# A change to a kernel

A Trainium2 kernel in Tile for eight cores. Each change is traced through the code before it is run; then its result is given, and at the end why.

## The reference

~~~python
import numpy as np
import jax
import jax.numpy as jnp
def _softmax(x, axis=-1):
    return jax.nn.softmax(x, axis=axis)
def _gelu(x):
    return jax.nn.gelu(x, approximate=True)
def _silu(x):
    return jax.nn.silu(x)
def _sigmoid(x):
    return jax.nn.sigmoid(x)
def _layernorm(x, axis=-1, eps=1e-05):
    m = jnp.mean(x, axis=axis, keepdims=True)
    v = jnp.var(x, axis=axis, keepdims=True)
    return (x - m) / jnp.sqrt(v + eps)
def _scatter_add(tgt, idx, src, axis=0):
    return tgt.at[idx].add(src)
def _segment_sum(src, seg, n):
    return jax.ops.segment_sum(src, seg, n)
kernel_name = 'mk_xattn_seq_d1_seqx_r4_30b351'
def setup_float32(seed: int=0):
    np.random.seed(seed)
    _w = jnp.asarray
    def _rec_inputs():
        import jax
        import jax.numpy as jnp
        _rk = jax.random.key(0)
        x = -0.0001233 + 1 * jax.random.normal(jax.random.fold_in(_rk, 1), (128, 128, 320), jnp.float32)
        _lenS = 128 - jax.random.randint(jax.random.fold_in(_rk, 7), (128,), 0, max(1, 128 // 4) + 1, jnp.int32)
        _lenS2 = 128 - jax.random.randint(jax.random.fold_in(_rk, 8), (128,), 0, max(1, 128 // 4) + 1, jnp.int32)
        _ctx_2048P = jax.random.normal(jax.random.fold_in(_rk, 11), (128, 16, 512), jnp.float32)
        _ctx_2048c = jax.random.dirichlet(jax.random.fold_in(_rk, 511), 0.3 * jnp.ones((16,), jnp.float32), (128, 128))
        _ctx_2048t = jnp.einsum('bsk,bkd->bsd', _ctx_2048c, _ctx_2048P)
        _ctx_2048t = _ctx_2048t * jax.lax.rsqrt(jnp.mean(jnp.square(_ctx_2048t)) + 1e-12) * 0.953939
        ctx_2048 = 0.00266749 + 0.998873 * (_ctx_2048t + 0.3 * jax.random.normal(jax.random.fold_in(_rk, 611), (128, 128, 512), jnp.float32))
        return (x, ctx_2048)
    x, ctx_2048 = _rec_inputs()
    def _L0_xattn_setup():
        import jax, jax.numpy as jnp
        import numpy as np
        B, S, C = (2, 1024, 320)
        CA = 512
        HEADS = 20
        HD = C // HEADS
        N_TXT, N_OBJ, N_OTH, N_IP = (77, 4, 4, 16)
        SCALE_OBJ = SCALE_OTH = SCALE_IP = 1.0
        RESCALE = 1.0
        def _heads(x):
            b, l, _ = x.shape
            return x.reshape(b, l, HEADS, HD).transpose(0, 2, 1, 3)
        def _merge(x):
            b, h, l, d = x.shape
            return x.transpose(0, 2, 1, 3).reshape(b, l, h * d)
        def _sdpa(q, k, v):
            scale = 1.0 / np.sqrt(HD).astype(np.float32)
            s = jnp.einsum('bhqd,bhkd->bhqk', q, k) * scale
            p = jax.nn.softmax(s, axis=-1)
            return jnp.einsum('bhqk,bhkd->bhqd', p, v)
        key = jax.random.key(0)
        ks = jax.random.split(key, 16)
        g = lambda k, shp, fan: jax.random.normal(k, shp, jnp.float32) / np.sqrt(fan).astype(np.float32)
        return {'hidden_states': jax.random.normal(ks[0], (B, S, C), jnp.float32), 'encoder_hidden_states': jax.random.normal(ks[1], (B, N_TXT + N_OBJ + N_OTH + N_IP, CA), jnp.float32), 'to_q_w': g(ks[2], (C, C), C), 'to_k_w': g(ks[3], (CA, C), CA), 'to_v_w': g(ks[4], (CA, C), CA), 'to_k_object_w': g(ks[5], (CA, C), CA), 'to_v_object_w': g(ks[6], (CA, C), CA), 'to_k_others_w': g(ks[7], (CA, C), CA), 'to_v_others_w': g(ks[8], (CA, C), CA), 'to_k_ip_w': g(ks[9], (CA, C), CA), 'to_v_ip_w': g(ks[10], (CA, C), CA), 'to_out_w': g(ks[11], (C, C), C), 'to_out_b': jnp.zeros((C,), jnp.float32)}
    _L0_xattn_all = _L0_xattn_setup()
    _L0_xattn_in = {k: v for k, v in _L0_xattn_all.items() if k in ('to_q_w', 'to_k_w', 'to_v_w', 'to_k_object_w', 'to_v_object_w', 'to_k_others_w', 'to_v_others_w', 'to_k_ip_w', 'to_v_ip_w', 'to_out_w', 'to_out_b')}
    del _L0_xattn_all
    return {'x': x, 'ctx_2048': ctx_2048, 'L0_xattn_to_q_w': _L0_xattn_in['to_q_w'], 'L0_xattn_to_k_w': _L0_xattn_in['to_k_w'], 'L0_xattn_to_v_w': _L0_xattn_in['to_v_w'], 'L0_xattn_to_k_object_w': _L0_xattn_in['to_k_object_w'], 'L0_xattn_to_v_object_w': _L0_xattn_in['to_v_object_w'], 'L0_xattn_to_k_others_w': _L0_xattn_in['to_k_others_w'], 'L0_xattn_to_v_others_w': _L0_xattn_in['to_v_others_w'], 'L0_xattn_to_k_ip_w': _L0_xattn_in['to_k_ip_w'], 'L0_xattn_to_v_ip_w': _L0_xattn_in['to_v_ip_w'], 'L0_xattn_to_out_w': _L0_xattn_in['to_out_w'], 'L0_xattn_to_out_b': _L0_xattn_in['to_out_b']}
def reference_float32(x, ctx_2048, L0_xattn_to_q_w, L0_xattn_to_k_w, L0_xattn_to_v_w, L0_xattn_to_k_object_w, L0_xattn_to_v_object_w, L0_xattn_to_k_others_w, L0_xattn_to_v_others_w, L0_xattn_to_k_ip_w, L0_xattn_to_v_ip_w, L0_xattn_to_out_w, L0_xattn_to_out_b):
    import jax
    import jax.numpy as jnp
    def _L0_xattn_ref(hidden_states, encoder_hidden_states, to_q_w, to_k_w, to_v_w, to_k_object_w, to_v_object_w, to_k_others_w, to_v_others_w, to_k_ip_w, to_v_ip_w, to_out_w, to_out_b):
        import jax, jax.numpy as jnp
        import numpy as np
        B, S, C = (2, 1024, 320)
        CA = 512
        HEADS = 20
        HD = C // HEADS
        N_TXT, N_OBJ, N_OTH, N_IP = (77, 4, 4, 16)
        SCALE_OBJ = SCALE_OTH = SCALE_IP = 1.0
        RESCALE = 1.0
        def _heads(x):
            b, l, _ = x.shape
            return x.reshape(b, l, HEADS, HD).transpose(0, 2, 1, 3)
        def _merge(x):
            b, h, l, d = x.shape
            return x.transpose(0, 2, 1, 3).reshape(b, l, h * d)
        def _sdpa(q, k, v):
            scale = 1.0 / np.sqrt(HD).astype(np.float32)
            s = jnp.einsum('bhqd,bhkd->bhqk', q, k) * scale
            p = jax.nn.softmax(s, axis=-1)
            return jnp.einsum('bhqk,bhkd->bhqd', p, v)
        residual = hidden_states
        end = N_TXT
        ehs_txt = encoder_hidden_states[:, :end]
        ehs_obj = encoder_hidden_states[:, end:end + N_OBJ]
        ehs_oth = encoder_hidden_states[:, end + N_OBJ:end + N_OBJ + N_OTH]
        ehs_ip = encoder_hidden_states[:, end + N_OBJ + N_OTH:]
        q = _heads(hidden_states @ to_q_w)
        h_txt = _sdpa(q, _heads(ehs_txt @ to_k_w), _heads(ehs_txt @ to_v_w))
        h_obj = _sdpa(q, _heads(ehs_obj @ to_k_object_w), _heads(ehs_obj @ to_v_object_w))
        h_oth = _sdpa(q, _heads(ehs_oth @ to_k_others_w), _heads(ehs_oth @ to_v_others_w))
        h_ip = _sdpa(q, _heads(ehs_ip @ to_k_ip_w), _heads(ehs_ip @ to_v_ip_w))
        out = _merge(h_txt) + SCALE_OBJ * _merge(h_obj) + SCALE_OTH * _merge(h_oth) + SCALE_IP * _merge(h_ip)
        out = out @ to_out_w + to_out_b
        out = (out + residual) / RESCALE
        return out
    x = _L0_xattn_ref(x, ctx_2048, L0_xattn_to_q_w, L0_xattn_to_k_w, L0_xattn_to_v_w, L0_xattn_to_k_object_w, L0_xattn_to_v_object_w, L0_xattn_to_k_others_w, L0_xattn_to_v_others_w, L0_xattn_to_k_ip_w, L0_xattn_to_v_ip_w, L0_xattn_to_out_w, L0_xattn_to_out_b)
    return x
_drawn_inputs = setup_float32
def setup_float32(seed=0):
    import zlib
    import numpy as np
    out = dict(_drawn_inputs(seed))
    spreads = {'L0_xattn_to_out_b': (0.0, 0.1)}
    factors = {}
    for name, (base, spread) in spreads.items():
        noise = np.random.default_rng([zlib.crc32(name.encode()), seed]).standard_normal(out[name].shape)
        drawn = base * np.exp(spread * noise) if base else spread * noise
        out[name] = jnp.asarray(drawn.astype(out[name].dtype))
    for name, factor in factors.items():
        out[name] = (out[name] * factor).astype(out[name].dtype)
    return out
def setup_inputs():
    return {k: jnp.asarray(v).astype(jnp.bfloat16) for k, v in setup_float32(0).items()}
def reference(**inputs):
    out = reference_float32(**{k: v.astype(jnp.float32) for k, v in inputs.items()})
    return jax.tree.map(lambda v: v.astype(jnp.bfloat16), out)
~~~

## The kernel

This version passes the check below.

~~~python
import contextlib
import itertools
from concourse import mybir, bass
from concourse.libnrt import get_dma_mask_from_physical, logical_to_physical_core_id, PhysicalAddress
from concourse.masks import make_identity
P = 128
BF = mybir.dt.bfloat16
F32 = mybir.dt.float32
AF = mybir.ActivationFunctionType
ALU = mybir.AluOpType
AX = mybir.AxisListType
NB, S, C, CA, H, D = 16, 128, 320, 512, 20, 16
SEGS = [(0, 0, 77, 0), (3, 85, 128, 77)]
NK = 120
PFX = "L0_xattn_to_"
WK = ["k_w", "k_object_w", "k_others_w", "k_ip_w"]
WV = ["v_w", "v_object_w", "v_others_w", "v_ip_w"]
NCHUNK = 8
PER = NB // NCHUNK
NLAND = 4
SEND = 17
BIG = 2.0 ** 90
PE_SUM, PE_RES = 6, 7
SPLIT = 5
TR, OP, LATE, EARLY = 13, 15, 8, 2
PTB = (3, 3, 3)
MANUAL = {mybir.EngineType.SP, mybir.EngineType.Pool}
def input_shard_spec():
    return {}
def kernel(tc, ins, outs):
    nc = tc.nc
    x, ctx = ins["x"], ins["ctx_2048"]
    out = outs[0]
    ov = out.rearrange("b q c -> q b c")
    w = {k[len(PFX):]: v for k, v in ins.items() if k.startswith(PFX)}
    NG = NB // 4
    keep = contextlib.ExitStack()
    const = keep.enter_context(tc.sbuf_pool(name="const", bufs=1))
    ps = keep.enter_context(tc.psum_pool(name="ps", bufs=2))
    with (
        keep,
        contextlib.ExitStack() as fast,
    ):
        big = fast.enter_context(tc.sbuf_pool(name="big", bufs=1))
        work = fast.enter_context(tc.sbuf_pool(name="work", bufs=2))
        wq = const.tile([P, 6, C], BF, name="wq")
        wkv = [const.tile([P, 4, 2 * C], BF, name=f"wkv{s}") for s in range(4)]
        wo = const.tile([P, 3, C], BF, name="wo")
        bias = const.tile([P, C], BF, name="bias")
        xTs = [big.tile([P, 5, 256], BF, name=f"xT{g}") for g in range(NG)]
        cTs = [big.tile([P, 4, 512], BF, name=f"cT{g}") for g in range(NG)]
        vaug = [big.tile([P, 4, 4, H, D + 1], BF, name=f"vaug{i}") for i in range(2)]
        st = [big.tile([P, 4, H, D + 1], BF, name=f"st{i}") for i in range(2)]
        wide = lambda j: PER * C + 2 * (j % NLAND == NLAND - 1)
        mine = [big.tile([P, wide(j)], BF, name=f"mine{j}") for j in range(NCHUNK)]
        land = [big.tile([P, 7, wide(j)], BF, name=f"land{j}") for j in range(NLAND)]
        ident = const.tile([P, P], BF, name="ident")
        mk = const.tile([P, 4], F32, name="mk")
        me = const.tile([P, 1], F32, name="me")
        mo = const.tile([P, 1], F32, name="mo")
        rsum = const.tile([P, 4 * H], F32, name="rsum")
        esum = const.tile([P, NB, 3], F32, name="esum")
        ones = const.tile([P, 1], BF, name="ones")
        spsum = ps.tile([P, 2, 512], F32, name="s", tag="s")
        pid = nc.sync.partition_id()
        def load_xT(g):
            src = x[bass.ds(pid * NB + 4 * g, 4)].rearrange("b (i t) c -> (b i) (t c)", t=2)
            nc.sync.dma_start_transpose(out=xTs[g][:], in_=src)
        def load_cT(g):
            nc.sync.dma_start_transpose(out=cTs[g][:], in_=ctx[bass.ds(pid * NB + 4 * g, 4)].rearrange("b s c -> (b s) c"))
        def load_xn(g):
            xn = work.tile([P, 4, C], BF, name="xn")
            nc.sync.dma_start(out=xn[:], in_=x[bass.ds(pid * NB + 4 * g, 4)].rearrange("b q c -> q b c"))
            return xn
        def load_k(eng, s):
            eng.dma_start(out=wkv[s][:, :, 0:C], in_=w[WK[s]].rearrange("(k p) c -> p k c", p=P))
        def load_v(eng, s):
            eng.dma_start(out=wkv[s][:, :, C:2 * C], in_=w[WV[s]].rearrange("(k p) c -> p k c", p=P))
        qw, ow = w["q_w"], w["out_w"]
        nc.scalar.dma_start(out=wq[:, 0:2, :], in_=qw[0:256].rearrange("(k p) c -> p k c", p=P))
        nc.scalar.dma_start(out=wq[0:64, 2, :], in_=qw[256:320])
        nc.scalar.dma_start(out=wq[64:128, 3, :], in_=qw[0:64])
        nc.scalar.dma_start(out=wq[:, 4:6, :], in_=qw[64:320].rearrange("(k p) c -> p k c", p=P))
        load_k(nc.scalar, 0)
        load_xT(0)
        cs = const.tile([NB, 8, CA], BF, name="cs")
        nc.sync.dma_start(out=cs[:], in_=ctx[bass.ds(pid * NB, NB), 77:85, :])
        load_cT(0)
        for i in (3, 1, 2):
            load_k(nc.sync, i)
        for i in (0, 3, 1, 2):
            load_v(nc.sync, i)
        load_xT(1)
        junk = const.tile([P, 512], BF, name="junk")
        nc.gpsimd.memset(junk[:], 0.0)
        nc.vector.memset(wq[64:128, 2, :], 0.0)
        nc.vector.memset(wq[0:64, 3, :], 0.0)
        nc.gpsimd.memset(mk[:], 1.0)
        nc.gpsimd.memset(rsum[:], 0.0)
        nc.gpsimd.memset(ones[:], 1.0)
        nc.gpsimd.memset(land[-1][:, :, PER * C:], 0.0)
        nc.gpsimd.memset(mine[-1][:, PER * C:], 0.0)
        nc.gpsimd.affine_select(out=mk[:], in_=mk[:], pattern=[[-32, 4]], compare_op=ALU.is_ge, fill=0.0, base=0, channel_multiplier=1)
        nc.gpsimd.affine_select(out=mk[:], in_=mk[:], pattern=[[32, 4]], compare_op=ALU.is_ge, fill=0.0, base=15, channel_multiplier=-1)
        nc.vector.tensor_reduce(out=me[:], in_=mk[:], axis=AX.X, op=ALU.add)
        nc.vector.tensor_scalar(mo[:], me[:], -1.0, 1.0, ALU.mult, ALU.add)
        make_identity(nc, ident[:])
        nc.vector.memset(vaug[0][:], 0.0)
        nc.vector.memset(st[0][:, :, :, D:D + 1], 1.0)
        nc.vector.memset(st[1][:, :, :, D:D + 1], 1.0)
        nc.gpsimd.memset(vaug[1][:], 0.0)
        def misc(shape, dt=F32):
            return ps.tile(shape, dt, name="m", tag="m")
        def proj(g, zs):
            xT, cT = xTs[g], cTs[g]
            if g not in res:
                q = work.tile([P, 5, 256], BF, name="q")
                ke = work.tile([P, 5, 256], BF, name="ke")
                ko = work.tile([P, 5, 256], BF, name="ko")
                kr = work.tile([P, 3, 512], BF, name="kr")
                res[g] = (q, ke, ko, vaug[g % 2], kr)
            q, ke, ko, va, kr = res[g]
            s1 = st[g % 2]
            nz = len(zs)
            nb, z0 = 2 * nz, zs[0]
            bsl = slice(z0, 4, 3 - nz)
            zsl = slice(z0, z0 + nz)
            csl = slice(128 * z0, 128 * (z0 + nz))
            def keys(t, row, a=0, b=NK):
                if isinstance(row, int):
                    return t[:, row, 0:256].rearrange("p (z s) -> p z s", z=2)[:, zsl, a:b]
                return t[:, row, 0:256].rearrange("p n (z s) -> p n z s", z=2)[:, :, zsl, a:b]
            ks = {0: [(0, 0), (1, 1), (2, 2)], 1: [(3, 2), (4, 3), (5, 4)]}
            cv = cT[:].rearrange("p k (b s) -> p k b s", b=4)
            xv = xT[:].rearrange("p k (b i) -> p k b i", b=4)
            def kvproj(col):
                pk = misc([P, nb, 128])
                for s, a, b, o in SEGS:
                    for k in range(4):
                        nc.tensor.matmul(pk[:, :, o:o + b - a], lhsT=wkv[s][:, k, col:col + 128], rhs=cv[:, k, bsl, a:b],
                                         start=k == 0, stop=k == 3)
                return pk
            def kvhalf(pk, i, col):
                for s, a, b, o in SEGS:
                    for k in range(4):
                        for n in range(2):
                            nc.tensor.matmul(pk[64 * n:64 * n + 64, i, :, o:o + b - a], lhsT=wkv[s][:, k, col:col + 64],
                                             rhs=cv[:, k, 2 * n + z0:2 * n + z0 + nz, a:b], start=k == 0, stop=k == 3)
            for m in range(2):
                pq = misc([P, 2, nb, 64])
                for par in range(2):
                    for n, (kw, kx) in enumerate(ks[par]):
                        nc.tensor.matmul(pq[:, par], lhsT=wq[:, kw, m * 128:m * 128 + 128], rhs=xv[:, kx, bsl, :], start=n == 0, stop=n == 2)
                qv = q[:, 2 * m:2 * m + 2, csl].rearrange("p n (b i t) -> p t (n b) i", b=nz, t=2) if nz == 2 else \
                    q[:, 2 * m:2 * m + 2, csl].rearrange("p n (i t) -> p t n i", t=2)
                nc.scalar.copy(qv, pq[:])
                yield
            pq = misc([P, 2, nz, 64])
            for par in range(2):
                for n, (kw, kx) in enumerate(ks[par]):
                    for h in range(2):
                        nc.tensor.matmul(pq[64 * h:64 * h + 64, par], lhsT=wq[:, kw, 256:320],
                                         rhs=xv[:, kx, 2 * h + z0:2 * h + z0 + nz, :], start=n == 0, stop=n == 2)
            nc.scalar.copy(q[:, 4, csl].rearrange("p (b i t) -> p t b i", b=nz, t=2), pq[:])
            yield
            for m in range(2):
                pk = kvproj(128 * m)
                pv_ = pk[:, :, 0:NK].rearrange("p (n b) s -> p n b s", n=2)
                nc.scalar.activation(keys(ke, slice(2 * m, 2 * m + 2)), pv_, AF.Copy, scale=me[:])
                nc.vector.tensor_scalar(keys(ko, slice(2 * m, 2 * m + 2)), pv_, mo[:], None, ALU.mult)
                for dst, src in ((ke, kes), (ko, kos)):
                    nc.gpsimd.tensor_copy(keys(dst, slice(2 * m, 2 * m + 2), NK, P), src[:, m, g, :, zsl, :])
                yield
            pk = misc([P, 2, nz, 128])
            kvhalf(pk, 0, 256)
            kvhalf(pk, 1, C)
            nc.scalar.activation(keys(ke, 4), pk[:, 0, :, 0:NK], AF.Copy, scale=me[:])
            nc.vector.tensor_scalar(keys(ko, 4), pk[:, 0, :, 0:NK], mo[:], None, ALU.mult)
            for dst, src in ((ke, kes), (ko, kos)):
                for n in range(2):
                    rr = slice(64 * n, 64 * n + 64)
                    nc.gpsimd.tensor_copy(keys(dst, 4, NK, P)[rr], src[rr, 2, g, n, zsl, :])
            nc.scalar.copy(keys(kr, 0), pk[:, 1, :, 0:NK])
            yield
            for m in range(2):
                pk = kvproj(384 + 128 * m)
                nc.scalar.copy(kr[:, 1 + m, :].rearrange("p (n z s) -> p n z s", n=2, z=2)[:, :, zsl, 0:NK],
                               pk[:, :, 0:NK].rearrange("p (n b) s -> p n b s", n=2))
                yield
            for z in zs:
                tv = misc([P, 5, 128], BF)
                nc.tensor.transpose(tv[0:NK, 0], kr[:, 0, z * 128:z * 128 + NK], ident[:])
                for n in range(2):
                    c0 = (2 * n + z) * 128
                    for m in range(2):
                        nc.tensor.transpose(tv[0:NK, 1 + 2 * n + m], kr[:, 1 + m, c0:c0 + NK], ident[:])
                nc.vector.tensor_copy(s1[0:NK, z:4:2, 0:4, 0:D], tv[0:NK, 0].rearrange("p (b h d) -> p b h d", b=2, d=D))
                nc.vector.tensor_copy(s1[0:NK, z:4:2, 4:H, 0:D], tv[0:NK, 1:5].rearrange("p (b m) (h d) -> p b (m h) d", b=2, d=D))
                if z == zs[-1]:
                    if zs[0] == 0:
                        for s in (1, 2):
                            nc.sync.dma_start(out=vaug[g % 2][NK + 4 * (s - 1):NK + 4 * s, :, s],
                                              in_=vdram[:, :, :].rearrange("(s t b) h d -> s t b h d", s=2, t=4)[s - 1, :, 4 * g:4 * g + 4])
                    for s, a, b, o in SEGS:
                        nc.sync.dma_start(out=va[o:o + b - a, bsl, s], in_=s1[o:o + b - a, bsl])
                yield
        kes = const.tile([P, 3, NG, 2, 2, 8], BF, name="kes")
        kos = const.tile([P, 3, NG, 2, 2, 8], BF, name="kos")
        vsp = const.tile([P, H, D + 1], BF, name="vsp")
        vdram = nc.dram_tensor("vdram", [P, H, D + 1], BF)
        def specials():
            csT = const.tile([P, 4, P], BF, name="csT")
            tc_ = misc([P, 4, 8, NB], BF)
            for k in range(4):
                for t in range(8):
                    nc.tensor.transpose(tc_[:, k, t], cs[:, t, 128 * k:128 * k + 128], ident[0:NB, 0:NB])
            nc.vector.tensor_copy(csT[:], tc_[:].rearrange("p k t b -> p k (t b)"))
            yield
            pk = misc([P, 3, 8, NB])
            for m in range(3):
                for i in range(2):
                    for k in range(4):
                        for n in ((0,) if m < 2 else (0, 1)):
                            rr = slice(0, 128) if m < 2 else slice(64 * n, 64 * n + 64)
                            nc.tensor.matmul(pk[rr, m, 4 * i:4 * i + 4], lhsT=wkv[1 + i][:, k, 128 * m:min(128 * m + 128, C)],
                                             rhs=csT[:, k, 64 * i:64 * i + 64], start=k == 0, stop=k == 3)
            for dst, msk in ((kes, me), (kos, mo)):
                nc.vector.tensor_scalar(dst[:].rearrange("p m g n z s -> p m (g n z) s"), pk[:].rearrange("p m s b -> p m b s"), msk[:], None, ALU.mult)
            yield
            pw = misc([P, C])
            for k in range(4):
                for i in range(2):
                    nc.tensor.matmul(pw[64 * i:64 * i + 64], lhsT=csT[:, k, 64 * i:64 * i + 64], rhs=wkv[1 + i][:, k, C:2 * C],
                                     start=k == 0, stop=k == 3)
            nc.vector.memset(vsp[:, :, D:D + 1], 1.0)
            nc.vector.tensor_copy(vsp[:, :, 0:D], pw[:].rearrange("p (h d) -> p h d", d=D))
            nc.sync.dma_start(out=vdram[:, :, :], in_=vsp[:])
            yield
        res, pts, xbs, ots, ons, tps = {}, {}, {}, {}, {}, {}
        def s_unit(t, u):
            g, p, n = t // 4, t // 2, t % 2
            z = p % 2
            b = z + 2 * n
            q, ke, ko, va, _ = res[g]
            if u == 1:
                return
            us = (2,) if u == 2 else (0, 1)
            w_ = 256 if u == 2 else 512
            sps = {v: ps.tile([P, 2, 512], F32, name="s", tag="s") for v in us}
            c0 = z * 128
            for m in ((2,) if u == 2 else (0, 1)):
                for e, kk in enumerate((ke, ko)):
                    for v in us:
                        for i in range(2):
                            r = 2 * (n if u == 2 else v) + i
                            rr = slice(32 * r, 32 * r + 32)
                            row = 4 if u == 2 else 2 * m + n
                            cc0 = (2 * (m % 2) + e) * 128
                            nc.tensor.matmul(sps[v][:, i, cc0:cc0 + 128], lhsT=kk[rr, row, c0:c0 + 128],
                                             rhs=q[rr, row, c0:c0 + 128], start=True, stop=True, tile_position=(32 * r, 0))
            for v in us:
                pt = work.tile([P, 2, w_], BF, name=f"pt{v}", bufs=PTB[v])
                nc.scalar.activation(pt[:], sps[v][:, :, 0:w_], AF.Exp, scale=0.25, accum_out=esum[:, t, v:v + 1])
                pts[t, v] = pt
        def pv(t, gi):
            g, p, n = t // 4, t // 2, t % 2
            b = p % 2 + 2 * n
            va = res[g][3]
            if gi == 0:
                ons[p, n] = (work.tile([P, 4, C], BF, name="on", bufs=4), work.tile([P, 4 * H], F32, name="rl", bufs=4))
            on, rl = ons[p, n]
            h0, nh = ((0, 7), (7, 7), (14, 6))[gi]
            tg = "m" if t >= NB - 2 and gi == 1 else "o"
            o = ps.tile([P, 7, 4, D + 1], F32, name=tg, tag=tg)
            for j in range(nh):
                h = h0 + j
                m, r, e = h // 8, (h % 8) // 2, h % 2
                pt = pts[t, 2 if m == 2 else r // 2]
                cc0 = (2 * (m % 2) + e) * 128
                nc.tensor.matmul(o[:, j], lhsT=pt[:, r % 2, cc0:cc0 + 128], rhs=va[:, b, :, h, :], start=True, stop=True)
            rv = rl[:, 4 * h0:4 * (h0 + nh)].rearrange("p (h s) -> p h s", s=4)
            nc.vector.reciprocal(rv, o[:, 0:nh, :, D])
            nc.vector.tensor_tensor(on[:].rearrange("p s (h d) -> p h s d", d=D)[:, h0:h0 + nh],
                                    o[:, 0:nh, :, 0:D], rv.unsqueeze(3).to_broadcast([P, nh, 4, D]), ALU.mult)
            if gi == 2 and t < NB - 1:
                nc.gpsimd.tensor_tensor(rsum[:], rsum[:], rl[:], ALU.add)
            elif gi == 2:
                tot = work.tile([P, 3], F32, name="tot", bufs=1)
                for i, part in enumerate((esum[:].rearrange("p b u -> p (b u)"), rsum[:], rl[:])):
                    nc.vector.tensor_reduce(out=tot[:, i:i + 1], in_=part, axis=AX.X, op=ALU.add)
                nc.vector.tensor_tensor(tot[:, 0:1], tot[:, 0:1], tot[:, 1:2], ALU.add)
                nc.vector.tensor_tensor(mine[-1][:, PER * C:PER * C + 1], tot[:, 0:1], tot[:, 2:3], ALU.add)
            if gi == 2 and p < PE_SUM:
                t2 = work.tile([P, 2, C], BF, name="t2")
                nc.gpsimd.tensor_tensor(t2[:], on[:, 0:2], on[:, 2:4], ALU.add)
                os_ = work.tile([P, 1, C], BF, name="os", bufs=4)
                nc.gpsimd.tensor_tensor(os_[:, 0], t2[:, 0], t2[:, 1], ALU.add)
                ons[p, n] = (os_, rl)
        def trans(p):
            ot = work.tile([P, 5, 128], BF, name="ot")
            tp = misc([P, 5, 128], BF)
            for n in range(2):
                src = ons[p, n][0]
                for m in range(2):
                    nc.tensor.transpose(tp[:, 2 * n + m], src[:, 0, m * 128:m * 128 + 128], ident[:])
                nc.tensor.transpose(tp[64 * n:64 * n + 64, 4], src[:, 0, 256:320], ident[:])
            nc.vector.tensor_copy(ot[:], tp[:])
            ots[p] = ot
        def trans_sum(p, n):
            if n == 0:
                ots[p] = work.tile([P, 5, 128], BF, name="ot")
            ot, src = ots[p], ons[p, n][0]
            tp = ps.tile([P, 4, 128], F32, name="s", tag="s")
            for m in range(3):
                w_ = 128 if m < 2 else 64
                dst = tp[:, m] if m < 2 else tp[64 * n:64 * n + 64, 2]
                for k in range(4):
                    nc.tensor.matmul(dst, lhsT=src[:, k, m * 128:m * 128 + w_], rhs=ident[:], start=k == 0, stop=k == 3)
            nc.scalar.copy(ot[:, 2 * n:2 * n + 2], tp[:, 0:2])
            nc.scalar.copy(ot[64 * n:64 * n + 64, 4], tp[64 * n:64 * n + 64, 2])
        def oproj(p, ns=(0, 1)):
            g, z = divmod(p, 2)
            ot = ots[p]
            if len(ns) == 2:
                pos = [misc([P, C]) for n in ns]
                for n in ns:
                    nc.tensor.matmul(pos[n][:], lhsT=ot[:, 2 * n], rhs=wo[:, 0], start=True, stop=False)
                    nc.tensor.matmul(pos[n][:], lhsT=ot[:, 2 * n + 1], rhs=wo[:, 1], start=False, stop=False)
                for n in ns:
                    rr = slice(64 * n, 64 * n + 64)
                    nc.tensor.matmul(pos[n][:], lhsT=ot[rr, 4], rhs=wo[rr, 2], start=False, stop=True)
                for n in ns:
                    nc.vector.tensor_tensor(mine[p][:, n * C:n * C + C], pos[n][:], xbs[g][1][:, z + 2 * n], ALU.add)
                return
            for n in ns:
                po = misc([P, C])
                rr = slice(64 * n, 64 * n + 64)
                if p >= PE_RES:
                    nc.tensor.matmul(po[:], lhsT=ident[:], rhs=xbs[g][0][:, z + 2 * n], start=True, stop=False)
                    nc.tensor.matmul(po[:], lhsT=ident[:], rhs=bias[:], start=False, stop=False)
                nc.tensor.matmul(po[:], lhsT=ot[:, 2 * n], rhs=wo[:, 0], start=p < PE_RES, stop=False)
                nc.tensor.matmul(po[:], lhsT=ot[:, 2 * n + 1], rhs=wo[:, 1], start=False, stop=False)
                nc.tensor.matmul(po[:], lhsT=ot[rr, 4], rhs=wo[rr, 2], start=False, stop=True)
                dst = mine[p][:, n * C:n * C + C]
                if p < PE_RES:
                    nc.vector.tensor_tensor(dst, po[:], xbs[g][1][:, z + 2 * n], ALU.add)
                else:
                    nc.scalar.copy(dst, po[:])
        def residual_load(g):
            xbs[g] = (load_xn(g), work.tile([P, 4, C], F32, name="xb"))
        def residual(g, z):
            xn, xb = xbs[g]
            nc.gpsimd.tensor_tensor(xb[:, z:z + 3:2], xn[:, z:z + 3:2], bias[:].unsqueeze(1).to_broadcast([P, 2, C]), ALU.add)
        def obatches(r, j):
            b0 = r * NB + 4 * (j // 2) + j % 2
            return ov[:, b0:b0 + 3:2, :]
        def oothers(j, n):
            return out.rearrange("(r b) q c -> q r b c", r=8)[:, 1:8, 4 * (j // 2) + j % 2 + 2 * n, :]
        ENG = [mybir.EngineType.Pool, mybir.EngineType.SP]
        units = [(j, n) for j in range(NCHUNK) for n in ((None,) if j < SPLIT else (0, 1))]
        first_half = sum(j < NLAND for j, n in units)
        def part(j, n):
            i = units.index((j, n))
            cols = slice(0, PER * C) if n is None else slice(n * C, n * C + C + 2 * n * (j == NCHUNK - 1))
            return i - first_half * (j >= NLAND), cols
        def own(j, ns=(0, 1)):
            sl = slice(ns[0], ns[-1] + 1)
            nc.sync.dma_start(out=obatches(0, j)[:, sl], in_=mine[j][:, 0:PER * C].rearrange("p (n c) -> p n c", c=C)[:, sl])
        def send(cc, j, first, n=None):
            k, cols = part(j, n)
            for arm in tc.SwitchCoreId(ENG, n=256):
                r = arm.logical % 8
                if r == 0:
                    if first:
                        cc.wait_entry_barrier(synchronizes=[])
                    if n is None:
                        own(j)
                else:
                    ph = logical_to_physical_core_id(arm.logical - r, arm.pa.node_id, trn_type="TRN2")
                    pa = PhysicalAddress.from_phys(ph)
                    mask = get_dma_mask_from_physical(arm.pa.phys, ph)
                    cc.remote_dma(land[j % NLAND][:, r - 1, cols], mine[j][:, cols], remote_sem=cc.sems[k],
                                  pid=pa.pnc, routing_id=pa.rid, dma_engine_mask=mask)
        def store(cc, j, n=None):
            k, cols = part(j, n)
            l = land[j % NLAND]
            for arm in tc.SwitchCoreId(ENG, n=256):
                if arm.logical % 8 == 0:
                    cc.wait_inc(cc.sems[k], 80, acquire=[l[:, :, cols]])
                    for i in range(2) if n is None else (n,):
                        nc.sync.dma_start(out=oothers(j, i), in_=l[:, :, i * C:i * C + C])
                    if n == 0 and j > SPLIT:
                        own(j - 1)
                    if n == 1 and j == NCHUNK - 1:
                        own(j, (0,))
                        own(j, (1,))
        NP = 2 * NG
        todo = {}
        def at(i, f, *a):
            todo.setdefault(i, []).append((f, a))
        for t in range(NB):
            b = 3 * t
            for u in range(3):
                at(b + u, s_unit, t, u)
                at(b + 3 + u, pv, t, u)
        for p in range(NP):
            b = 6 * p
            if p < PE_RES:
                at(b + 4, residual, p // 2, p % 2)
            if p < PE_SUM:
                early = EARLY * (p == PE_SUM - 1)
                at(b + TR - early, trans, p)
                at(b + OP - early, oproj, p)
            else:
                for n in range(2):
                    at(b + 3 * n + LATE, trans_sum, p, n)
                    at(b + 3 * n + LATE + 1, oproj, p, (n,))
        last = max(todo)
        sched = tc.manual_schedule(engines=MANUAL)
        sched.__enter__()
        def warm(n):
            for _ in range(n):
                nc.tensor.matmul(spsum[:, 0, :], lhsT=junk[:, 0:128], rhs=junk[:], start=True, stop=True)
        warm(14)
        spec = specials()
        for n, _ in enumerate(proj(0, (0,))):
            if n < 3:
                warm(4)
            if n in (1, 2, 6):
                next(spec)
            if n == 6:
                load_cT(1)
        nc.sync.dma_start(out=wo[:, 0:2, :], in_=ow[0:256].rearrange("(k p) c -> p k c", p=P))
        nc.sync.dma_start(out=wo[0:64, 2, :], in_=ow[256:320])
        nc.sync.dma_start(out=wo[64:128, 2, :], in_=ow[256:320])
        nc.sync.dma_start(out=bias[:], in_=w["out_b"][:].unsqueeze(0).to_broadcast([P, C]))
        def gather(cc, j, first):
            if j < SPLIT:
                i = 6 * j + (SEND if j < PE_SUM else LATE + 4)
                at(i, send, cc, j, first)
                at(i + (3 if j < SPLIT - 1 else 1), store, cc, j)
            else:
                for n in range(2):
                    i = 6 * j + (LATE + 1 + 3 * n if j >= PE_SUM else OP - EARLY)
                    at(i, send, cc, j, first, n)
                    at(i, store, cc, j, n)
        feed = iter(())
        def run(lo, hi):
            nonlocal feed
            for i in range(lo, hi):
                if i == 0:
                    feed = itertools.chain(proj(0, (1,)), proj(1, (0, 1)))
                if i == 12:
                    feed = proj(2, (0, 1))
                if i in (2, 6):
                    g = 2 + i // 6
                    load_xT(g)
                    load_cT(g)
                    residual_load(g - 2)
                if i == 24:
                    feed = itertools.chain(proj(3, (0,)), proj(3, (1,)))
                if i % 12 == 6 and 12 < i < 12 * NG - 12:
                    residual_load(i // 12 + 1)
                n = {0: 4, 1: 3, 2: 3}.get(i, 1) if i < 12 else 1
                for f, a in todo.get(i, ()):
                    f(*a)
                for _ in range(n):
                    next(feed, None)
        cut = 6 * (NLAND - 1) + SEND + 4
        assert cut <= 6 * NLAND + SEND
        run(0, 12)
        for g in range(NG):
            nc.gpsimd.tensor_copy(land[0][0:1, 0, g:g + 1], xTs[g][0:1, 4, 0:1])
            nc.gpsimd.tensor_copy(land[0][0:1, 0, 8 + g:9 + g], cTs[g][0:1, 3, 0:1])
        with tc.collective(replica_groups=[list(range(8))], shared_outs=[l[:] for l in land], sems=NLAND, alternate_barrier_sems=True) as cc:
            for j in range(NLAND):
                gather(cc, j, j == 0)
            run(12, cut)
        with tc.collective(replica_groups=[list(range(8))], shared_outs=[l[:] for l in land], sems=len(units) - first_half, alternate_barrier_sems=True) as cc:
            for j in range(NLAND, NCHUNK):
                gather(cc, j, j == NLAND)
            run(cut, last + 1)
        sched.__exit__(None, None, None)
        tsum = ps.tile([1, 8], F32, name="m", tag="m")
        nc.tensor.matmul(tsum[:, 0:1], lhsT=ones[:], rhs=mine[-1][:, PER * C:PER * C + 1], start=True, stop=True)
        nc.tensor.matmul(tsum[:, 1:8], lhsT=ones[:], rhs=land[-1][:, :, PER * C], start=True, stop=True)
        good = const.tile([1, 8], F32, name="good")
        fine = const.tile([1, 1], F32, name="fine")
        nc.vector.tensor_scalar(good[:], tsum[:], BIG, None, ALU.is_le)
        nc.vector.tensor_reduce(out=fine[:], in_=good[:], axis=AX.X, op=ALU.min)
        fine = nc.values_load(fine[:].bitcast(mybir.dt.int32), min_val=0, max_val=0x3F800000)
        fast.close()
        fb = keep.enter_context(tc.sbuf_pool(name="fb", bufs=1))
        with tc.If(fine == 0):
            exact(nc, tc, fb, ps, x, ctx, out, wq, wkv, wo, bias, ident, me, mo)
def exact(nc, tc, fb, ps, x, ctx, out, wq, wkv, wo, bias, ident, me, mo):
    segs = [(0, 77), (77, 81), (81, 85), (85, 128)]
    cm = fb.tile([P, 4, 4, P], BF, name="cm")
    nc.vector.memset(cm[:], 0.0)
    def misc(shape, dt=F32):
        return ps.tile(shape, dt, name="m", tag="m")
    with tc.For_i(0, 8 * NB) as b:
        xn = fb.tile([P, C], BF, name="xn")
        cn = fb.tile([P, CA], BF, name="cn")
        nc.sync.dma_start(out=xn[:], in_=x[bass.ds(b, 1)].rearrange("b q c -> q (b c)"))
        nc.sync.dma_start(out=cn[:], in_=ctx[bass.ds(b, 1)].rearrange("b s c -> s (b c)"))
        tp = misc([P, 8, P], BF)
        width = (P, P, C - 2 * P)
        for m, w_ in enumerate(width):
            nc.tensor.transpose(tp[0:w_, m], xn[:, P * m:P * m + w_], ident[:])
        for k in range(4):
            nc.tensor.transpose(tp[:, 3 + k], cn[:, P * k:P * k + P], ident[:])
        xT = fb.tile([P, 3, P], BF, name="xT")
        cT = fb.tile([P, 4, P], BF, name="cT")
        nc.vector.tensor_copy(xT[:, 0:2], tp[:, 0:2])
        nc.vector.tensor_copy(xT[0:64, 2], tp[0:64, 2])
        nc.vector.tensor_copy(cT[:], tp[:, 3:7])
        for s, (a, e) in enumerate(segs):
            nc.vector.tensor_copy(cm[:, s, :, a:e], cT[:, :, a:e])
        q = fb.tile([P, 3, P], BF, name="q")
        kk = [fb.tile([P, 3, P], BF, name=f"kk{i}") for i in range(2)]
        for m, w_ in enumerate(width):
            pq = misc([P, 2, P])
            for k, h_ in enumerate(width):
                nc.tensor.matmul(pq[0:w_, 0], lhsT=wq[0:h_, k, P * m:P * m + w_], rhs=xT[0:h_, k], start=k == 0, stop=k == 2)
            for s, (a, e) in enumerate(segs):
                for k in range(4):
                    nc.tensor.matmul(pq[0:w_, 1, a:e], lhsT=wkv[s][:, k, P * m:P * m + w_], rhs=cT[:, k, a:e], start=k == 0, stop=k == 3)
            nc.vector.tensor_copy(q[0:w_, m], pq[0:w_, 0])
            for i, msk in enumerate((me, mo)):
                nc.vector.tensor_scalar(kk[i][0:w_, m], pq[0:w_, 1], msk[0:w_], None, ALU.mult)
        pv = misc([P, C])
        for i, (s, k) in enumerate(itertools.product(range(4), range(4))):
            nc.tensor.matmul(pv[:], lhsT=cm[:, s, k], rhs=wkv[s][:, k, C:2 * C], start=i == 0, stop=i == 15)
        vn = fb.tile([P, C], BF, name="vn")
        nc.vector.tensor_copy(vn[:], pv[:])
        on = fb.tile([P, C], BF, name="on")
        for u, (ms, v) in enumerate((((0, 1), 0), ((0, 1), 1), ((2,), 0))):
            G = 2 * len(ms)
            sp = ps.tile([P, 2, 512], F32, name="s", tag="s")
            for m in ms:
                for e in range(2):
                    for i in range(2):
                        r = 2 * v + i
                        rr = slice(32 * r, 32 * r + 32)
                        c0 = (2 * (m % 2) + e) * P
                        nc.tensor.matmul(sp[:, i, c0:c0 + P], lhsT=q[rr, m], rhs=kk[e][rr, m], start=True, stop=True, tile_position=(32 * r, 0))
            sv = sp[:, :, 0:G * P].rearrange("p i (g k) -> p i g k", k=P)
            mx = fb.tile([P, 2, G, 4], F32, name=f"mx{u}")
            den = fb.tile([P, 2, G, 4], F32, name=f"den{u}")
            ex = fb.tile([P, 2, G, P], F32, name=f"ex{u}")
            pn = fb.tile([P, 2, G, P], BF, name=f"pn{u}")
            for s, (a, e) in enumerate(segs):
                nc.vector.tensor_reduce(out=mx[:, :, :, s], in_=sv[:, :, :, a:e], axis=AX.X, op=ALU.max)
                for i in range(2):
                    nc.vector.tensor_tensor(ex[:, i, :, a:e], sv[:, i, :, a:e], mx[:, i, :, s:s + 1].to_broadcast([P, G, e - a]), ALU.subtract)
            nc.scalar.activation(ex[:], ex[:], AF.Exp, scale=0.25)
            for s, (a, e) in enumerate(segs):
                nc.vector.tensor_reduce(out=den[:, :, :, s], in_=ex[:, :, :, a:e], axis=AX.X, op=ALU.add)
            nc.vector.reciprocal(den[:], den[:])
            for s, (a, e) in enumerate(segs):
                for i in range(2):
                    nc.vector.tensor_tensor(pn[:, i, :, a:e], ex[:, i, :, a:e], den[:, i, :, s:s + 1].to_broadcast([P, G, e - a]), ALU.mult)
            pt = ps.tile([P, 2 * G, P], BF, name="s", tag="s")
            for i in range(2):
                for h in range(G):
                    nc.tensor.transpose(pt[:, G * i + h], pn[:, i, h], ident[:])
            pb = fb.tile([P, 2 * G, P], BF, name=f"pb{u}")
            nc.vector.tensor_copy(pb[:], pt[:])
            po = misc([P, 2 * G, D])
            for i in range(2):
                for h in range(G):
                    head = 8 * ms[h // 2] + 2 * (2 * v + i) + h % 2
                    nc.tensor.matmul(po[:, G * i + h], lhsT=pb[:, G * i + h], rhs=vn[:, D * head:D * head + D], start=True, stop=True)
                    nc.vector.tensor_copy(on[:, D * head:D * head + D], po[:, G * i + h])
        tq = misc([P, 3, P], BF)
        oT = fb.tile([P, 3, P], BF, name="oT")
        for m, w_ in enumerate(width):
            nc.tensor.transpose(tq[0:w_, m], on[:, P * m:P * m + w_], ident[:])
            nc.vector.tensor_copy(oT[0:w_, m], tq[0:w_, m])
        py = misc([P, C])
        for k, h_ in enumerate(width):
            nc.tensor.matmul(py[:], lhsT=oT[0:h_, k], rhs=wo[0:h_, k], start=k == 0, stop=k == 2)
        xb = fb.tile([P, C], F32, name="xb")
        y = fb.tile([P, C], BF, name="y")
        nc.vector.tensor_tensor(xb[:], xn[:], bias[:], ALU.add)
        nc.vector.tensor_tensor(y[:], py[:], xb[:], ALU.add)
        nc.sync.dma_start(out=out[bass.ds(b, 1)].rearrange("b q c -> q (b c)"), in_=y[:])
~~~

## The check

Each version is built for the chip and then run in the instruction-level simulator with its race detector on. The run must end, and the outputs must be finite and agree with the reference within bounds. A version can fail by a data race, a semaphore race, a deadlock, NaN or inf, wrong values, a read of memory that it has not written, or a refusal by the build. The simulator fills memory that was never written with NaN and refuses most reads of bytes that still belong to an earlier tile. Tile gives a tile its slot at its first write; tiles of one tag take their slots in the order in which the code first writes them, while other ready work may be reordered; a deadlock over slots is found when the kernel is built. The race detector takes semaphore waits and drains, with what follows from them, as order. Queue order serves between TensorE's matmuls and transposes, except in the row-tile case below; on another engine it does not order a compute instruction's write after an earlier compute instruction's read, whatever the distance. It also counts as data races, when nothing orders them, two engines on one PSUM bank and 32-partition quadrant, reads included; two matmuls from different row tiles of one tiling mode into one bank and quadrant; and two Pool instructions in which different Q7 cores both read or both write the same 16 partitions, the cores being counted from each operand's start partition. A wait on an engine's compute instruction covers its earlier compute instructions. Most reads of SBUF or PSUM bytes last written under another tensor's name are refused, padding included.

## Change 1, to the kernel above

~~~diff
--- before.py
+++ after.py
@@ -346,6 +346,26 @@
                     nc.vector.tensor_tensor(dst, po[:], xbs[g][1][:, z + 2 * n], ALU.add)
                 else:
                     nc.scalar.copy(dst, po[:])
+        def last_batch():
+            p, n = NP - 1, 1
+            src = ons[p, n][0]
+            po = ps.tile([P, C], F32, name="o", tag="o")
+            nc.tensor.matmul(po[:], lhsT=ident[:], rhs=xbs[NG - 1][0][:, NB % 4 + 3], start=True, stop=False)
+            nc.tensor.matmul(po[:], lhsT=ident[:], rhs=bias[:], start=False, stop=False)
+            tp = ps.tile([P, 2, 512], F32, name="s", tag="s")
+            ot = [work.tile([P, 128], BF, name=f"lt{m}", bufs=1) for m in range(3)]
+            where = [(0, 0, 128), (1, 0, 128), (1, 128, 64)]
+            for m, (i, c0, w_) in enumerate(where):
+                for k in range(4):
+                    nc.tensor.matmul(tp[0:w_, i, c0:c0 + 128], lhsT=src[:, k, m * 128:m * 128 + w_], rhs=ident[:], start=k == 0, stop=k == 3)
+            nc.scalar.copy(ot[0][:], tp[:, 0, 0:128])
+            nc.scalar.copy(ot[1][:], tp[:, 1, 0:128])
+            nc.vector.tensor_copy(ot[2][0:64], tp[0:64, 1, 128:256])
+            for m, (i, c0, w_) in enumerate(where):
+                nc.tensor.matmul(po[:], lhsT=ot[m][0:w_], rhs=wo[0:w_, m], start=False, stop=m == 2)
+            half = C // 2
+            nc.scalar.copy(mine[p][:, C:C + half], po[:, 0:half])
+            nc.vector.tensor_copy(mine[p][:, C + half:2 * C], po[:, half:C])
         def residual_load(g):
             xbs[g] = (load_xn(g), work.tile([P, 4, C], F32, name="xb"))
         def residual(g, z):
@@ -413,8 +433,11 @@
                 at(b + OP - early, oproj, p)
             else:
                 for n in range(2):
-                    at(b + 3 * n + LATE, trans_sum, p, n)
-                    at(b + 3 * n + LATE + 1, oproj, p, (n,))
+                    if 2 * p + n == NB - 1:
+                        at(b + 3 * n + LATE, last_batch)
+                    else:
+                        at(b + 3 * n + LATE, trans_sum, p, n)
+                        at(b + 3 * n + LATE + 1, oproj, p, (n,))
         last = max(todo)
         sched = tc.manual_schedule(engines=MANUAL)
         sched.__enter__()
~~~

### Trace

1. The diff, hunk by hunk.
 - Hunk 1 adds `last_batch()`. It reads `ons[7, 1][0]`, `xbs[3][0][:, 3]`, `bias`, `ident` and `wo`. It takes one PSUM tile of tag "o" and one of tag "s", adds work tiles `lt0`, `lt1`, `lt2` (256 B each, one buffer), and writes `mine[7][:, 320:480]` from ScalarE and `mine[7][:, 480:640]` from VectorE.
 - Hunk 2 changes the plan for p = 7, n = 1. One entry at `b + 3 * n + LATE` replaces `trans_sum` there and `oproj` one step later. It touches the keys of `todo`, and `last = max(todo)` follows directly.

2. Indices in `last_batch`. `NP - 1` = 7. For t = 15, p = 7 and n = 1, and `if gi == 2 and p < PE_SUM` is false, so `ons[7, 1][0]` is still the `[P, 4, C]` tile, and `src[:, k, ...]` is legal for k = 0..3. `NB % 4 + 3` = 3, which equals the old z + 2n = 1 + 2. `residual_load(3)` runs at i = 30 (30 % 12 = 6 and 12 < 30 < 36). The inputs exist under these names.

3. Transposing matmuls. m = 0 writes `tp[0:128, 0, 0:128]`, m = 1 writes `tp[0:128, 1, 0:128]`, and m = 2 writes `tp[0:64, 1, 128:256]`. Does the start of m = 2 damage m = 1 in the same bank? The m = 1 group has issued all four of its matmuls by then. The Trainium skill's page on PSUM says a `first_mm` clears bits, not data, and m = 1 adds nothing afterwards. The values stand.

4. Bank sharing between engines. `nc.scalar.copy(ot[1][:], tp[:, 1, 0:128])` and `nc.vector.tensor_copy(ot[2][0:64], tp[0:64, 1, 128:256])` read one bank in quadrants 0 and 1. The two reads of `po` in the halves copy share a bank as well. Are they ordered? Each pair lies within one tensor, and Tile serializes any same-bank pair of two engines within a tensor. No conflict remains, only lost overlap.

5. The accumulation into `po`. The start comes with the `ident` and residual matmul. Then follow bias and m = 0, 1, 2, with stop at m = 2. The groups in `tp` lie in other banks, so nothing clears `po`'s bits. `ot[2][0:64]` and `wo[0:64, 2]` both start at partition 0 with K = 64, and `wo[0:64, 2, :]` is loaded from `ow[256:320]`. ot[0] pairs with rows 0..127 of `ow` and ot[1] with 128..255. The arithmetic is right.

6. PSUM space and slots. Tag "s" holds 2 × 2 banks, "m" 2 and "o" 2, eight in all. `po` is 1280 B, within the bank of tag "o". The last "o" tile before it is from pv(15, 2) at i = 50, whose readers are all written earlier than i = 53. The "s" tile follows trans_sum(7, 0) at i = 50, whose readers are also earlier. No slot cycle appears.

7. SBUF bytes per partition, padded to 32.
 - const: wq 3840, wkv 20480, wo 1920, bias 640, ident 256, mk/me/mo 96, rsum 320, esum 192, ones 32, cs 8192, junk 1024, kes/kos 1536, vsp 704, csT 1024, good/fine 64; total 40320.
 - big: xT 10240, cT 16384, vaug 21760, st 5440, mine 10272, land 35872; total 99968.
 - work: q/ke/ko 15360, kr 6144, xn 5120, xb 10240, pt0/pt1 12288, pt2 3072, on 10240, rl 1280, tot 32, t2 2560, os 2560, ot 2560; total 71456, and 72224 with the new 768.
 - The sum is 212512 against about 212,800, so about 300 B are left. It fits by the printed tiles; any tile that the helpers allocate is not visible.

8. Now the plan's keys. For t = 15, `s_unit` reaches 47 and `pv` reaches 45 + 3 + 2 = 50. For p = 5, `oproj` is at 30 + 15 - 2 = 43. For p = 6, `oproj` with n = 1 is at 36 + 3 + 9 = 48. For p = 7, n = 0, the keys are 50 and 51. For p = 7, n = 1, the old keys were 53 and 54, and now only 53 exists. Hence `last = max(todo)` falls from 54 to 53.

9. Who else uses 54? `gather` for j = 7, n = 1 computes `i = 6*j + (LATE + 1 + 3*n ...)` = 42 + 12 = 54, and adds `send` and `store` there. These are added after `last` was computed, and `last` is not recomputed. The loop is `run(cut, last + 1)` with cut = 18 + 17 + 4 = 39, now `range(39, 54)`, whose final trip is i = 53. Before the change it was `range(39, 55)`. No later `run` exists, so entry 54 is never executed.

10. Consequences. `send(cc, 7, False, 1)` does not issue, so nothing reaches columns 320..641 of `land[3]` in the second round. `store(cc, 7, 1)` does not issue either. That removes `oothers(7, 1)`, batch 15 of cores 1..7. It also removes `own(7, (0,))` and `own(7, (1,))`, batches 13 and 15 of core 0, because `own` is called for j = 7 only from that branch. Send 7/0 has `n` = 0, so its `if n is None` is false, and store 7/0 only calls `own(6)`. Nine of the 128 batches of `out` are never written.

11. Could this hang instead? Both the remote increment of `cc.sems[6]` and its wait vanish together, so no wait is left unmet. The other ten sends and stores are intact. How the collective's end treats an unused semaphore is not in the printed lines.

12. Could the fallback fill the gap? The test reads `mine[-1][:, 640:641]`, which pv(15, 2) writes, and `land[-1][:, :, 640]`, which the memset set to 0.0. The new sums do not arrive, but the zeros are written and finite and pass `is_le` BIG. `fine` is nonzero, so `exact` is skipped. The final reads are of written bytes, so no refusal comes there.

13. Weighing. The arithmetic and bank use of `last_batch` hold. The certain fault, on every schedule, is the shortened plan: the last send and store are dropped and nine batches of `out` stay as the simulator filled them, with NaN. The forecast is that the run ends and the output check finds NaN. Less likely, the output buffer starts finite and the values are wrong, or the thin SBUF margin makes the build refuse.

Verdict before the run: it produces NaN or inf (chance of passing: 3 in 100).

### Result

The version gave wrong values.

~~~text
AssertionError: relative error 2.597681e-01 > 2e-2
assert 0.2597681292400069 < 0.02
~~~

## Trying a fix

Steps 9 and 10 found this fault. Nine missing batches of 128, if left as zeros and of typical size, give about sqrt(9/128) = 0.265, near the reported 2.597681e-01 against the 2e-2 bound. The bound must come from `todo` after `gather` fills it.

~~~diff
--- before.py
+++ after.py
@@ -439,5 +439,4 @@
                         at(b + 3 * n + LATE, trans_sum, p, n)
                         at(b + 3 * n + LATE + 1, oproj, p, (n,))
-        last = max(todo)
         sched = tc.manual_schedule(engines=MANUAL)
         sched.__enter__()
@@ -503,5 +502,5 @@
             for j in range(NLAND, NCHUNK):
                 gather(cc, j, j == NLAND)
-            run(cut, last + 1)
+            run(cut, max(todo) + 1)
         sched.__exit__(None, None, None)
         tsum = ps.tile([1, 8], F32, name="m", tag="m")
~~~

After the second `gather` loop the largest key is 54, so `run` covers 39 to 54 and issues send 7/1 on `cc.sems[6]`, its store and both calls of `own(7, ...)`. `last_batch` at 53 is written before that send, and Tile orders the reads of `mine[7][:, 320:640]` in that tail after both half copies. No bytes or slots are added. The remaining risk is a race in the newly issued tail, but its transfers are those of the passing kernel. Chance of passing: 92 in 100.

The patched version passed the check.

The run confirms that the plan reaches 54 and that `last_batch`, with its banks, sums and space, passes the check; the patched version was not run on a chip. The patch cures the fault, adds no order and gives up no part of the change. `last` is removed, and no other printed line reads it. That the unstored batches read as zeros stays an inference from the error's size; no run printed them.

## Why change 1 failed

The bound of the last `run` must cover the largest key of `todo`. Reading it after the last `at` ensures that; an earlier reading serves only while no later `at` adds a larger key. The rule follows from the code alone: `run` visits only the indices in its range, and an entry beyond it emits no instruction. Before the change, the old `oproj` for p = 7, n = 1 sat at 42 + 3 + 8 + 1 = 54, the same index as the final `send` and `store`, and so hid the early reading. A chip would miss those stores too.

The trace in hindsight. Steps 8 to 10 found the cause and the right nine batches. Step 13 went wrong: "nine batches of `out` stay as the simulator filled them, with NaN". It applied the rule for never-written memory to the output tensor without checking that an unstored output starts as NaN. The message shows a finite relative error, so those bytes were finite, likely zeros.

The printed code does not say what an unwritten output holds. But the trace had the count at hand: nine of 128 batches missing fits "wrong values" in the text of the check as readily as NaN, and step 13 named that outcome only as less likely.

Step 11 left the unused semaphore open. Both the count that `cc.wait_inc` would declare and the remote send are absent, so no wait is left unmet. Step 7 miscounts `mine`: `wide(j)` adds two columns for both j = 3 and j = 7, so these tiles take 10304 bytes, not 10272. The total is 212544 bytes and about 300 are left, which still fits, and the patched version was built with the same tiles.

To carry over. When a change merges or moves entries of a step plan, recompute the loop's bound from where it is read, and compare it with the entries added afterwards. An output region that is never stored may show up as finite wrong values rather than NaN.
